# A change to a kernel

A Trainium2 kernel in raw Bass. Each change is traced through the code before it is run; then its result is given, and at the end why.

## The inputs

The reference program's inputs, by name, type and shape:

~~~text
L0_attn_x: float32 [4, 1024, 256]
L0_attn_Wq: float32 [256, 256]
L0_attn_bq: float32 [256]
L0_attn_Wk: float32 [256, 64]
L0_attn_bk: float32 [64]
L0_attn_Wv: float32 [256, 64]
L0_attn_bv: float32 [64]
L0_attn_Wc: float32 [64, 64]
L0_attn_We: float32 [64, 64]
L0_attn_Wo: float32 [256, 256]
L0_attn_bo: float32 [256]
L0_attn_gamma: float32 [256]
L0_attn_beta: float32 [256]
L0_ffn_W_r: float32 [256, 256]
L0_ffn_W_k: float32 [256, 256]
L0_ffn_W_v: float32 [256, 256]
L0_ffn_mu_r: float32 [256]
L0_ffn_mu_k: float32 [256]
~~~

## The kernel

This version passes the check below. Parts that the changes do not touch are left out, as marked.

~~~python
from contextlib import ExitStack
import numpy as np
import concourse.bass as bass
from concourse import mybir
P = 128
ALU = mybir.AluOpType
ACT = mybir.ActivationFunctionType
F32 = mybir.dt.float32
F32R = mybir.dt.float32r
AX_X = mybir.AxisListType.X
LN_EPS = 1e-5
DEN_EPS = 1e-6
def build(nc, x, wq, bq, wk, bk, wv, bv, wc, we, wo, bo, gamma, beta, w_r, w_k, w_v, mu_r, mu_k, out):
    NB, S, D = x.shape
    NC = S // P
    KD = D // P
    G, HD = 4, 16
    KV = G * HD
    HALF = P // 2
    T = NB * P
    XBUF, SLOTS = 3, 6
    assert D == 256 and NB == 4 and KV == wk.shape[1] and NC >= 4
    def chunk_at(dram, n):
        return dram[:, n * P:(n + 1) * P, :].rearrange("b t d -> t b d")
    with ExitStack() as ctx:
        def sb(name, *shape):
            return ctx.enter_context(nc.sbuf_tensor(name, [P, *shape], F32))
        def pair(name, *shape):
            return [sb(f"{name}{i}", *shape) for i in range(2)]
        def sem(name):
            return ctx.enter_context(nc.semaphore(name))
        def bank(name, *shape):
            return ctx.enter_context(nc.psum_tensor(name, [P, *shape], F32))
        def flat(t):
            names = "abcd"[:len(t.shape) - 1]
            return t[:] if len(names) == 1 else t[:].rearrange(f"p {' '.join(names)} -> p ({' '.join(names)})")
        def view(t, start, *shape):
            part = flat(t)[:, start:start + int(np.prod(shape))]
            names = "abcd"[:len(shape)]
            return part.rearrange(f"p ({' '.join(names)}) -> p {' '.join(names)}", **dict(zip(names, shape)))
        ps_z = bank("ps_z", G, 512)
        ps_y = bank("ps_y", 512)
        x0, x1, x2 = bank("ps_x0", 512), bank("ps_x1", 512), bank("ps_x2", 512)
        z0, z1, z2, z3 = (ps_z[:, g, :] for g in range(G))
        ident = sb("ident", P)
# ... lines 46 to 53 left out
        wcT, cewe = sb("wcT", 64), sb("cewe", KV)
        wkv_sb, bkv_bc = sb("wkv_sb", KD, 2 * KV), sb("bkv_bc", 2 * KV)
        bq_col, neg_bq, bq_1 = sb("bq_col", 2), sb("neg_bq", 2), sb("bq_1", 2)
        gamma_bc, beta_bc, bo_bc = sb("gamma_bc", D), sb("beta_bc", D), sb("bo_bc", D)
        mu_r_col, mu_k_col = sb("mu_r_col", KD), sb("mu_k_col", KD)
        wq_sb, wo_sb = sb("wq_sb", KD, 2, P), sb("wo_sb", 2, D)
        wrT, wkT, wvT = sb("wrT", KD, D), sb("wkT", KD, D), sb("wvT", KD, D)
        x_in = [sb(f"x_in{i}", NB, D) for i in range(XBUF)]
        a_tok, abo_tok, xb_tok = pair("a_tok", NB, D), pair("abo_tok", NB, D), pair("xb_tok", NB, D)
        x2_tok = [sb(f"x2_tok{i}", NB, D) for i in range(3)]
        stats0, mv0, rstd0, neg_mean0, nbias0 = sb("stats0", NB, 6), sb("mv0", NB, 2), sb("rstd0", NB), sb("neg_mean0", NB), sb("nbias0", NB)
        aT = sb("aT", KD, T)
        eq, qf = sb("eq", 2, T), pair("qf", 2, T)
        kb, ek, kf = sb("kb", NB, KV), sb("ek", NB, KV), sb("kf", NB, G, 2, HD)
        v_half, v_pad = sb("v_half", NB, 2, KV), pair("v_pad", NB, 2, G, 2, HD)
        kfT = pair("kfT", 2 * NB, 2, HALF)
        ksum = pair("ksum", NB, P)
        prod = sb("prod", 2, T)
        rden, rden_bc = sb("rden", P), pair("rden_bc", NB, 2, P)
        tail = pair("tail", NB, 2, HD)
        state = sb("state", SLOTS, NB, 2, HD)
        probs = pair("probs", G, 2 * P)
        oT = pair("oT", 2, NB, P)
        ka_p, wv_p = ([ctx.enter_context(nc.sbuf_tensor(f"{name}_{part}", [P, *shape], F32R)) for part in ("high", "low")]
                      for name, shape in (("ka", (2, T)), ("wv", (KD, D))))
        s_kd = sem("kf_doubled")
        wr_p = [ctx.enter_context(nc.sbuf_tensor(f"wr_{part}", [P, *(KD, D)], F32R)) for part in ("high", "low")]
        wr_split = sem("wr_split")
        xr_p = [ctx.enter_context(nc.sbuf_tensor(f"xr_{part}", [P, KD, T], F32R)) for part in ("high", "low")]
        s_xrh, s_xrl = sem("xr_high"), sem("xr_low")
        s_kah, s_kal, wv_split = sem("kact_high"), sem("kact_low"), sem("wv_split")
        y_tok, z_tok = sb("y_tok", NB, D), sb("z_tok", NB, D)
        stats1, mv1, rstd1 = sb("stats1", NB, 6), sb("mv1", NB, 2), sb("rstd1", NB)
        neg_mean1, nbias1 = sb("neg_mean1", NB), sb("nbias1", NB)
        s_nb1, s_n1 = sem("nbias1_ready"), sem("y_scaled")
        stats2, mv2, rstd2, neg_mean2, nbias2 = sb("stats2", NB, 6), sb("mv2", NB, 2), sb("rstd2", NB), sb("neg_mean2", NB), sb("nbias2", NB)
        zT, dz = sb("zT", KD, NB, P + 1), sb("dz", KD, NB, P)
        xk, xr = sb("xk", KD, NB, P), sb("xr", KD, NB, P)
# ... lines 92 to 100 left out
        prep_ps, prep_sb, ffn_w_ps, ffn_w_sb = sem("prep_ps"), sem("prep_sb"), sem("ffn_weights_ps"), sem("ffn_weights_ready")
        s_st0, s_rs0, s_nb0, s_a, s_xb, s_ab = (
            sem("stats0_done"), sem("rstd0_done"), sem("nbias0_ready"), sem("a_ready"), sem("xbeta_ready"), sem("abo_ready"))
        s_aT_ps, s_aT, s_q_ps, s_nq, s_eq, s_qf = (
            sem("aT_ps"), sem("aT_ready"), sem("q_ps"), sem("negq"), sem("expq"), sem("qf_ready"))
# ... lines 106 to 109 left out
        s_prod, s_den_ps, s_rden, s_rb_ps, s_rb = (
            sem("prod_ready"), sem("den_ps"), sem("rden_ready"), sem("rdenbc_ps"), sem("rdenbc_ready"))
# ... lines 112 to 115 left out
        s_zT_ps, s_zcar, s_zT, s_dz, s_xk, s_xr = (
            sem("zT_ps"), sem("zshift_ready"), sem("zT_ready"), sem("dz_ready"), sem("xk_ready"), sem("xr_ready"))
        s_last, s_den = sem("last_out_ready"), sem("den_ready")
        s_k_ps, s_rl, s_ka, s_r_ps, s_th, s_v_ps, s_gt, s_out = (
            sem("k_ps"), sem("relu_ready"), sem("kact_ready"), sem("r_ps"), sem("tanh_ready"), sem("v_ps"),
            sem("gated_ready"), sem("out_ready"))
        LAST = NC - 1
        FIRST = LAST - 2
        block = ctx.enter_context(nc.Block())
        kv_loads = [(wk_in[:], wk.rearrange("(k p) n -> p k n", p=P)), (wv_in[:], wv.rearrange("(k p) n -> p k n", p=P))]
        c_loads = [(wc_in[0:64, :], wc), (we_in[0:64, :], we)]
        bias_loads = [(bkv_col[0:64, 0:1], bk.rearrange("(n o) -> n o", o=1)),
                      (bkv_col[0:64, 1:2], bv.rearrange("(n o) -> n o", o=1))]
        q_loads = [(wq_in[:], wq.rearrange("(k p) n -> p k n", p=P))]
# ... lines 130 to 136 left out
        KV_IN, C_IN, BIAS_IN, Q_IN, FFN_IN, ROWS_IN = (
# ... lines 138 to 141 left out
            def load(n):
                if n >= XBUF:
                    sp.wait_ge(s_xb, n - XBUF + 1)
                    sp.wait_ge(s_a, 4 * (n - XBUF) + 4)
                sp.dma_start(x_in[n % XBUF][:], chunk_at(x, n)).then_inc(x_loaded[n % XBUF], 16)
# ... lines 147 to 175 left out
        def _(pool):
            PL = nc.gpsimd
            links = [0]
            def link(ins):
                links[0] += 1
                ins.then_inc(pool_link, 1)
                pool.wait_ge(pool_link, links[0])
            def rstd(dst, mv, done, value):
                PL.tensor_tensor(dst[:], mv[:, :, 1], ln_eps[:], ALU.add).then_inc(done, 1)
                pool.wait_ge(done, value)
                PL.tensor_tensor(dst[:], dst[:], neg_half[:], ALU.pow).then_inc(done, 1)
            def scale_and_bias(n, mv, neg_mean, dst, nbias, stats_done, done, bias_done):
                pool.wait_ge(stats_done, 8 * n + 8)
                PL.tensor_tensor(neg_mean[:], mv[:, :, 0], neg_one[:], ALU.mult).then_inc(bias_done, 1)
                rstd(dst, mv, done, 2 * n + 1)
                pool.wait_ge(done, 2 * n + 2)
                pool.wait_ge(bias_done, 2 * n + 1)
                PL.tensor_tensor(nbias[:], neg_mean[:], dst[:], ALU.mult).then_inc(bias_done, 1)
            def norm_x(n):
                if n >= 1:
                    pool.wait_ge(s_a, 4 * n)
                scale_and_bias(n, mv0, neg_mean0, rstd0, nbias0, s_st0, s_rs0, s_nb0)
            def first_norm(m):
                pool.wait_ge(s_st1, 8 * m + 8)
                if m >= 1:
                    pool.wait_ge(s_x2, 4 * m)
                rstd(rstd1, mv1, s_rs1, 2 * m + 1)
# ... lines 203 to 211 left out
            def second_norm(m):
                if m >= 1:
                    pool.wait_ge(s_z, 4 * m)
                scale_and_bias(m, mv2, neg_mean2, rstd2, nbias2, s_st2, s_rs2, s_nb2)
            def add_bo(n):
                pool.wait_ge(s_a, 4 * n + 4)
                if n >= 2:
                    pool.wait_ge(s_y, 2 * n - 2)
                PL.tensor_tensor(abo_tok[n % 2][:], a_tok[n % 2][:], bo_bc[:].unsqueeze(1).to_broadcast([P, NB, D]),
                                 ALU.add).then_inc(s_ab, 1)
            def add_beta(n):
                if n >= 2:
                    pool.wait_ge(s_x2, 4 * n - 4)
                pool.wait_ge(x_loaded[n % XBUF], x_value(n))
                PL.tensor_tensor(xb_tok[n % 2][:], x_in[n % XBUF][:], beta_bc[:].unsqueeze(1).to_broadcast([P, NB, D]),
                                 ALU.add).then_inc(s_xb, 1)
            def denominator_terms(n):
                pool.wait_ge(s_ks, 4 * n + 4)
                pool.wait_ge(s_qf, 2 * n + 2)
                if n >= 1:
                    pool.wait_ge(s_den_ps, n)
                PL.tensor_tensor(prod[:], qf[n % 2][:], flat(ksum[n % 2]).unsqueeze(1).to_broadcast([P, 2, T]),
                                 ALU.mult).then_inc(s_prod, 1)
            def token_difference(m):
                for k in range(KD):
                    pool.wait_ge(s_zT, 2 * m + k + 1)
                    if m >= 1:
                        pool.wait_ge(s_xr, 2 * m - 1 + k)
                    PL.tensor_tensor(dz[:, k], zT[:, k, :, 1:P + 1], zT[:, k, :, 0:P], ALU.subtract).then_inc(s_dz, 1)
            def finish(m):
                for i in range(2):
                    pool.wait_ge(s_gt, 2 * m + i + 1)
                    if m >= 1:
                        pool.wait_ge(out_stored[i], 16 * m)
                    PL.tensor_tensor(out_tok[:, 2 * i:2 * i + 2, :], tanh_r[:, i].rearrange("p (b d) -> p b d", b=2),
                                     x2_tok[m % 3][:, 2 * i:2 * i + 2, :], ALU.add).then_inc(s_out, 1)
            def low_parts(parts, whole, high, value, done):
                for k in range(KD):
                    pool.wait_ge(high, value + k + 1)
                    PL.tensor_tensor(flat(parts[1])[:, k * T:(k + 1) * T], whole(k),
                                     flat(parts[0])[:, k * T:(k + 1) * T].bitcast(F32), ALU.subtract).then_inc(done, 1)
            def step(c):
                n, m, f = c + 1, c - 1, c - 2
                if f >= 0:
                    token_difference(f)
                if n + 1 < NC:
                    norm_x(n + 1)
                if f >= 0:
                    add_bo(n)
                    first_norm(m)
                    add_beta(n)
                    denominator_terms(n)
                    second_norm(m)
                else:
                    if m >= 0:
                        scale_and_bias(m, mv1, neg_mean1, rstd1, nbias1, s_st1, s_rs1, s_nb1)
                        scale_residual(m)
                    else:
                        pool.wait_ge(s_kf, 2 * n + 2)
                    add_bo(n)
                    if m < 0:
                        add_beta(n)
                        pool.wait_ge(wr_split, 1)
                        PL.tensor_tensor(wr_p[1][:], wrT[:], wr_p[0][:].bitcast(F32), ALU.subtract).then_inc(wr_split, 1)
                    denominator_terms(n)
                    if m >= 0:
                        second_norm(m)
                        add_beta(n)
                    else:
                        pool.wait_ge(wv_split, 1)
                        PL.tensor_tensor(wv_p[1][:], wvT[:], wv_p[0][:].bitcast(F32), ALU.subtract).then_inc(wv_split, 1)
                if f >= 0:
                    finish(f)
            def low_xr(m):
                pool.wait_ge(s_r_ps, 2 * m)
                low_parts(xr_p, lambda k: xr[:, k].rearrange("p b t -> p (b t)"), s_xrh, 2 * (m - FIRST), s_xrl)
            def low_ka(m):
                pool.wait_ge(s_v_ps, 2 * m)
                low_parts(ka_p, lambda k: k_act[:, k, :], s_kah, 2 * m, s_kal)
            def finale(c):
                m, f = c - 1, c - 2
                token_difference(f)
                first_norm(m)
                low_xr(f)
                second_norm(m)
                low_ka(f)
                first_norm(c)
                token_difference(m)
                low_xr(m)
                second_norm(c)
# ... lines 302 to 345 left out
        def _(pe):
# ... lines 347 to 355 left out
            def keys_values(n):
                pe.wait_ge(s_aT, 2 * n + 2)
                for b in range(NB):
                    for k in range(KD):
                        last = mm(x0[:, b * P:(b + 1) * P], aT[:, k, b * P:(b + 1) * P], wkv_sb[:, k, :],
                                  start=(k == 0), stop=(k == KD - 1))
                last.then_inc(s_kv_ps, 1)
            def queries(n, a, bk_):
                for k in range(KD):
                    last = mm(bk_[:, :], wq_sb[:, k, a, :], aT[:, k, :], start=(k == 0), stop=(k == KD - 1))
                last.then_inc(s_q_ps, 1)
            def mix_r_parts(m, i, bk_):
                pe.wait_ge(s_xrh, 2 * (m - FIRST) + 2)
                for b in (2 * i, 2 * i + 1):
                    out = bk_[:, (b % 2) * D:(b % 2 + 1) * D]
                    for k in range(KD):
                        for part in range(2):
                            mm(out, xr_p[0][:, k, b * P:(b + 1) * P], wr_p[part][:, k, :], start=(k == 0 and part == 0), stop=False)
                    if b == 0:
                        pe.wait_ge(s_xrl, 2 * (m - FIRST) + 2)
                    for k in range(KD):
                        last = mm(out, xr_p[1][:, k, b * P:(b + 1) * P], wr_p[0][:, k, :], start=False, stop=(k == KD - 1))
                last.then_inc(s_r_ps, 1)
            def keys_transposed(n):
                pe.wait_ge(s_kf, 2 * n + 2)
                if n >= 1:
                    pe.wait_ge(s_kd, n)
                for b in range(NB):
                    last = tr(x2[:, b * P:(b + 1) * P], kf[:, b, :, :, :], ident[:])
                last.then_inc(s_kT_ps, 1)
# ... lines 386 to 394 left out
            def denominators(n):
                pe.wait_ge(s_prod, n + 1)
                for a in range(2):
                    for b in range(NB):
                        last = mm(x0[32 * b:32 * b + 32, 0:P], head_cols[:, a, :], prod[:, a, b * P:(b + 1) * P],
                                  start=(a == 0), stop=(a == 1), skip_group_check=True)
                last.then_inc(s_den_ps, 1)
# ... lines 402 to 409 left out
            def scores(c, b):
                if b == 0:
                    pe.wait_ge(s_kT, 2 * c + 2)
                    pe.wait_ge(s_qf, 2 * c + 2)
                    if c:
                        pe.wait_ge(s_pr, 8 * c)
                elif b == 1 and c < LAST:
                    pe.wait_ge(s_rb, c + 1)
                else:
                    pe.wait_ge(s_pr, 8 * c + 2 * b)
                for u in range(2):
                    for g in range(G):
                        rows, t0 = slice(32 * g, 32 * g + 32), b * P + HALF * u
                        last = mm(ps_z[:, g, u * P:(u + 1) * P], kfT[c % 2][rows, 2 * b + u, :, :],
                                  qf[c % 2][rows, :, t0:t0 + HALF], start=True, stop=True, skip_group_check=True)
                        if u and g % 2:
                            last.then_inc(s_sc, 1)
            def outputs(c, b):
                if b == 0:
                    pe.wait_ge(s_vp, 4 * c + 4)
                    pe.wait_ge(s_state, 4 * c + 3)
                if c or b:
                    pe.wait_ge(s_oT, 4 * c + b)
                off = (b % 2) * 2 * P
                for u in range(2):
                    slot, t0 = (2 * c + u) % SLOTS, b * P + HALF * u
                    for g in range(G):
                        rows = slice(32 * g, 32 * g + 32)
                        mm(ps_y[rows, off + u * P:off + (u + 1) * P], state[rows, slot, b, :, :],
                           qf[c % 2][rows, :, t0:t0 + HALF], start=(u == 0), stop=False, skip_group_check=True)
                pe.wait_ge(s_pr, 8 * c + 2 * b + 2)
                for u in range(2):
                    for g in range(G):
                        last = mm(ps_y[32 * g:32 * g + 32, off + u * P:off + (u + 1) * P], v_pad[c % 2][:, b, u, g, :, :],
                                  probs[b % 2][:, g, u * P:(u + 1) * P], start=False, stop=True, skip_group_check=True)
                last.then_inc(s_o, 1)
            def out_projection(m, i, bk_):
                for b in (2 * i, 2 * i + 1):
                    pe.wait_ge(s_oT, 4 * m + b + 1)
                    for a in range(2):
                        last = mm(bk_[:, (b % 2) * D:(b % 2 + 1) * D], oT[m % 2][:, a, b, :], wo_sb[:, a, :],
                                  start=(a == 0), stop=(a == 1))
                last.then_inc(s_y_ps, 1)
            def transpose_z(m, bk0, bk1):
                for b in range(NB):
                    pe.wait_ge(s_z, 4 * m + b + 1)
                    for k, bk_ in ((0, bk0), (1, bk1)):
                        last = tr(bk_[:, b * P:(b + 1) * P], z_tok[:, b, k * P:(k + 1) * P], ident[:])
                        if b == NB - 1:
                            last.then_inc(s_zT_ps, 1)
            def mix_k(m, n, bk_):
                for k in range(KD):
                    pe.wait_ge(s_xk, 2 * m + k + 1)
                    last = mm(bk_[:, :], wkT[:, k, n * P:(n + 1) * P], xk[:, k, :, :], start=(k == 0), stop=(k == KD - 1))
                last.then_inc(s_k_ps, 1)
            def mix_r(m, i, bk_):
                pe.wait_ge(s_xr, 2 * m + 2)
                for b in (2 * i, 2 * i + 1):
                    for k in range(KD):
                        last = mm(bk_[:, (b % 2) * D:(b % 2 + 1) * D], xr[:, k, b, :], wrT[:, k, :],
                                  start=(k == 0), stop=(k == KD - 1))
                last.then_inc(s_r_ps, 1)
            def mix_v_parts(m, i, bk_):
                pe.wait_ge(s_kah, 2 * m + 2)
# ... lines 474 to 483 left out
            def ffn_weight(i, bk_):
                for k in range(KD):
                    for n in range(KD):
                        last = tr(bk_[:, (k * KD + n) * P:(k * KD + n + 1) * P], ffn_in[i][:, n, k * P:(k + 1) * P], ident[:])
                last.then_inc(ffn_w_ps, 1)
            def step(c):
# ... lines 490 to 499 left out
                if m >= 0:
                    if f >= 0:
                        pe.wait_ge(s_zT, 2 * f + 2)
                    else:
                        pe.wait_ge(ffn_w_sb, 3)
                    out_projection(m, 0, x1)
                    pe.wait_ge(s_aT, 2 * n + 1)
                    out_projection(m, 1, x2)
                scores(c, 1)
                if m < 0:
                    pe.wait_ge(ffn_w_in, FFN_IN)
                    pe.wait_ge(s_qf, 2)
                    ffn_weight(0, x1)
                keys_values(n)
                if f >= 0:
                    pe.wait_ge(s_y, 2 * m + 1)
                    mix_r(f, 0, x1)
                    pe.wait_ge(s_y, 2 * m + 2)
                    mix_r(f, 1, x2)
                outputs(c, 0)
                scores(c, 2)
                pe.wait_ge(s_kv, 2 * n + 2)
                queries(n, 0, x0)
                if f >= 0:
                    pe.wait_ge(s_th, 2 * f + 1)
                elif m >= 0:
                    pe.wait_ge(s_y, 2 * m + 1)
                else:
                    pe.wait_ge(ffn_w_sb, 1)
                queries(n, 1, x1)
                outputs(c, 1)
                if f >= 0:
                    pe.wait_ge(s_th, 2 * f + 2)
                elif m >= 0:
                    pe.wait_ge(s_y, 2 * m + 2)
                keys_transposed(n)
                state_increments(n)
                scores(c, 3)
                pe.wait_ge(s_qf, 2 * n + 2)
                if f >= 0:
                    mix_k(f, 0, x1)
                    pe.wait_ge(s_tail, n + 1)
                    mix_k(f, 1, x0)
                elif m < 0:
                    ffn_weight(1, x1)
                outputs(c, 2)
                if f >= 0:
                    pe.wait_ge(s_rl, 2 * f + 2)
                else:
                    pe.wait_ge(s_tail, n + 1)
                    if m < 0:
                        pe.wait_ge(ffn_w_sb, 2)
                        ffn_weight(2, x1)
                if f >= 0:
# ... lines 554 to 625 left out
            def keep_busy(count):
                for _ in range(count):
                    mm(z3[:, 0:P], ident[:], ident[:], start=True, stop=True)
# ... lines 629 to 677 left out
        def _(act):
            AC = nc.scalar
            def copy(dst, src, **kw):
                return AC.activation(dst, src, ACT.Copy, **kw)
            def a_out(n, k):
                if n >= 1:
                    act.wait_ge(s_q_ps, 2 * n)
                act.wait_ge(s_aT_ps, 2 * n + k + 1)
                copy(aT[:, k, :], (x2, x0)[k][:, :]).then_inc(s_aT, 1)
            def keys(n):
                act.wait_ge(s_kv, 2 * n + 1)
                if n >= 1:
                    act.wait_ge(s_kf, 2 * n)
                AC.activation(ek[:], kb[:], ACT.Exp).then_inc(s_ek, 1)
                act.wait_ge(s_kv, 2 * n + 2)
                copy(v_half[0:HALF, :, 0, :], v_half[0:HALF, :, 1, :]).then_inc(s_vh, 1)
            def queries(n, a, bk_):
                act.wait_ge(s_q_ps, 2 * n + a + 1)
                if n >= 1:
                    act.wait_ge(s_qf, 2 * n - 1 + a)
                AC.activation(eq[:, a, :], bk_[:, :], ACT.Relu, bias=neg_bq[:, a:a + 1], scale=-1.0).then_inc(s_nq, 1)
                act.wait_ge(s_nq, 2 * n + a + 1)
                AC.activation(eq[:, a, :], eq[:, a, :], ACT.Exp, scale=-1.0).then_inc(s_eq, 1)
            def values(n):
                act.wait_ge(s_kv, 2 * n + 2)
                if n >= 2:
                    act.wait_ge(s_o, 4 * n - 4)
                for j in range(2):
                    for u in range(2):
                        copy(v_pad[n % 2][HALF * j:HALF * j + HALF, :, u, :, j, :],
                             v_half[HALF * u:HALF * u + HALF, :, 1, :].rearrange("p b (g d) -> p b g d", d=HD)
                             ).then_inc(s_vp, 1)
            def double_keys(n):
                act.wait_ge(s_kf, 2 * n + 2)
                copy(kf[:, :, :, 1, :], kf[:, :, :, 0, :]).then_inc(s_kd, 1)
            def state_blocks(n):
                act.wait_ge(s_tail, n + 1)
                for u in range(2):
                    for j in range(2):
                        copy(state[:, (2 * n + 1 + u) % SLOTS, :, j, :], tail[n % 2][:, :, u, :],
                             scale=row_mask[:, j:j + 1]).then_inc(s_state, 1)
            def keys_transposed(n):
                act.wait_ge(s_ks, 4 * n + 4)
                if n >= 2:
                    act.wait_ge(s_sc, 8 * n - 8)
                for j in range(2):
                    copy(kfT[n % 2][:, :, j, :], x2[:, :].rearrange("p (r s) -> p r s", s=HALF),
                         scale=row_mask[:, j:j + 1]).then_inc(s_kT, 1)
            def reciprocals(n):
                act.wait_ge(s_rb_ps, n + 1)
                if n >= 2:
                    act.wait_ge(s_oT, 4 * n - 4)
                copy(rden_bc[n % 2][:].rearrange("p b a t -> p b (a t)"), ps_z[:, :, 0:2 * P]).then_inc(s_rb, 1)
            def normalise_x(n):
                act.wait_ge(x_loaded[n % XBUF], x_value(n))
                act.wait_ge(s_nb0, 2 * n + 2)
                if n >= 2:
                    act.wait_ge(s_aT_ps, 2 * n - 2)
                    act.wait_ge(s_ab, n - 1)
                for b in range(NB):
                    AC.activation(a_tok[n % 2][:, b, :], x_in[n % XBUF][:, b, :], ACT.Identity, bias=nbias0[:, b:b + 1],
                                  scale=rstd0[:, b:b + 1]).then_inc(s_a, 1)
            def normalise_y(m):
                act.wait_ge(s_nb1, 2 * m + 2)
                for b in range(NB):
                    AC.activation(y_tok[:, b, :], y_tok[:, b, :], ACT.Identity, bias=nbias1[:, b:b + 1],
                                  scale=rstd1[:, b:b + 1]).then_inc(s_n1, 1)
            def normalise_z(m):
                act.wait_ge(s_nb2, 2 * m + 2)
                if m >= 1:
                    act.wait_ge(s_zT_ps, 2 * m)
                for b in range(NB):
                    AC.activation(z_tok[:, b, :], x2_tok[m % 3][:, b, :], ACT.Identity, bias=nbias2[:, b:b + 1],
                                  scale=rstd2[:, b:b + 1]).then_inc(s_z, 1)
            def shift_z(m, bk0, bk1):
                if m >= 1:
                    act.wait_ge(s_xr, 2 * m)
                copy(zT[:, :, :, 0], zT[:, :, :, P]).then_inc(s_zcar, 1)
                act.wait_ge(s_zcar, m + 1)
                for k, bk_ in ((0, bk0), (1, bk1)):
                    act.wait_ge(s_zT_ps, 2 * m + k + 1)
                    copy(zT[:, k, :, 1:P + 1], bk_[:, :].rearrange("p (b t) -> p b t", b=NB)).then_inc(s_zT, 1)
            def channel_k(m, n, bk_, parts=False):
                act.wait_ge(s_k_ps, 2 * m + n + 1)
                if m >= 1:
                    act.wait_ge(s_v_ps, 2 * m)
                AC.activation(k_act[:, n, :], bk_[:, :], ACT.Relu).then_inc(s_rl, 1)
                act.wait_ge(s_rl, 2 * m + n + 1)
                AC.activation(k_act[:, n, :], k_act[:, n, :], ACT.Square).then_inc(s_ka, 1)
                if parts:
                    act.wait_ge(s_ka, 2 * m + n + 1)
                    copy(ka_p[0][:, n, :], k_act[:, n, :]).then_inc(s_kah, 1)
            def gate_r(m, i, bk_):
                act.wait_ge(s_r_ps, 2 * m + i + 1)
                if m >= 1:
                    act.wait_ge(s_out, 2 * m - 1 + i)
                AC.activation(tanh_r[:, i, :], bk_[:, :], ACT.Tanh, scale=0.5).then_inc(s_th, 1)
            def high_part(parts, whole, ready, value, done, ks=range(KD)):
                for k in ks:
                    act.wait_ge(ready, value + k + 1)
                    copy(flat(parts[0])[:, k * T:(k + 1) * T], whole(k)).then_inc(done, 1)
            def step(c):
                n, m, f = c + 1, c - 1, c - 2
                if f >= 0:
                    shift_z(f, x0, x1)
                a_out(n, 0)
                reciprocals(c)
                a_out(n, 1)
                if c == 0:
                    act.wait_ge(ffn_w_ps, 1)
                    copy(flat(wrT), x1[:, :]).then_inc(ffn_w_sb, 1)
                if n + 1 < NC:
                    normalise_x(n + 1)
                keys(n)
                if f >= 0:
                    gate_r(f, 0, x1)
                if c == 1:
                    normalise_y(m)
                double_keys(n)
                if c == 0:
                    act.wait_ge(ffn_w_sb, 1)
                    copy(flat(wr_p[0]), flat(wrT)).then_inc(wr_split, 1)
                if f >= 0:
                    gate_r(f, 1, x2)
                queries(n, 0, x0)
                queries(n, 1, x1)
                values(n)
                state_blocks(n)
                if c == 0:
                    act.wait_ge(ffn_w_ps, 2)
                    copy(flat(wkT), x1[:, :]).then_inc(ffn_w_sb, 1)
                if f >= 0:
                    channel_k(f, 0, x1, True)
                    channel_k(f, 1, x0, True)
                if c == 0:
                    act.wait_ge(ffn_w_ps, 3)
                    copy(flat(wvT), x1[:, :], scale=0.5).then_inc(ffn_w_sb, 1)
                    act.wait_ge(ffn_w_sb, 3)
                    copy(flat(wv_p[0]), flat(wvT)).then_inc(wv_split, 1)
                keys_transposed(n)
                if m >= 0:
                    normalise_z(m)
            def high_xr(m):
                act.wait_ge(s_r_ps, 2 * m)
                high_part(xr_p, lambda k: xr[:, k].rearrange("p b t -> p (b t)"), s_xr, 2 * m, s_xrh)
            def finale(c):
                m, f = c - 1, c - 2
                act.wait_ge(s_rb_ps, c + 1)
                act.wait_ge(s_oT, 4 * c - 4)
                for b, bk_ in ((0, ps_y), (1, x2), (2, x0), (3, x1)):
                    copy(rden_bc[c % 2][:, b].rearrange("p a t -> p (a t)"), bk_[:, 0:2 * P]).then_inc(s_rb, 1)
                shift_z(f, x0, x1)
                high_xr(f)
                channel_k(f, 0, z0, True)
                channel_k(f, 1, z1, True)
                gate_r(f, 0, z2)
                gate_r(f, 1, z3)
                normalise_z(m)
                shift_z(m, x0, x2)
# ... lines 837 to 883 left out
        def _(dve):
            V = nc.vector
            def row_stats(src, stats, done, value, rows):
                for b in rows:
                    V.bn_stats(stats[:, b, :], src[:, b, :]).then_inc(done, 1)
            def row_means(stats, mv, done, value):
                dve.wait_ge(done, value + NB)
                V.memset(wait_carrier[:], 0.0)
                for b in range(NB):
                    V.bn_aggr(mv[:, b, :], stats[:, b, :]).then_inc(done, 1)
            def norm_x(n):
                dve.wait_ge(x_loaded[n % XBUF], x_value(n))
                if n >= 1:
                    dve.wait_ge(s_nb0, 2 * n)
                row_stats(x_in[n % XBUF], stats0, s_st0, 8 * n, range(NB))
                row_means(stats0, mv0, s_st0, 8 * n)
            def keys_values(n):
                dve.wait_ge(s_kv_ps, n + 1)
                if n >= 1:
                    dve.wait_ge(s_vp, 4 * n)
                    dve.wait_ge(s_dS_ps, n)
                kv = x0[:, :].rearrange("p (b n) -> p b n", b=NB)
                bias = bkv_bc[:].unsqueeze(1).to_broadcast([P, NB, 2 * KV])
                V.tensor_tensor(kb[:], kv[:, :, 0:KV], bias[:, :, 0:KV], ALU.add).then_inc(s_kv, 1)
                V.tensor_tensor(v_half[:, :, 1, :], kv[:, :, KV:2 * KV], bias[:, :, KV:2 * KV], ALU.add).then_inc(s_kv, 1)
# ... lines 909 to 916 left out
            def queries(n, a, bk_):
                dve.wait_ge(s_eq, 2 * n + a + 1)
                V.scalar_tensor_tensor(out=qf[n % 2][:, a, :], in0=bk_[:, :], scalar=bq_1[:, a:a + 1],
                                       in1=eq[:, a, :], op0=ALU.add, op1=ALU.max).then_inc(s_qf, 1)
# ... lines 921 to 928 left out
            def states(n):
                dve.wait_ge(s_dS_ps, n + 1)
                V.tensor_tensor(tail[n % 2][:], x0[:, 0:NB * 2 * HD].rearrange("p (b u d) -> p b u d", b=NB, u=2),
                                tail[(n - 1) % 2][:, :, 1:2, :].to_broadcast([P, NB, 2, HD]), ALU.add).then_inc(s_tail, 1)
# ... lines 933 to 939 left out
            def prepare_denominators():
                dve.wait_ge(s_ks, 4)
                dve.wait_ge(s_qf, 2)
                V.tensor_tensor(prod[:], qf[0][:], flat(ksum[0]).unsqueeze(1).to_broadcast([P, 2, T]),
                                ALU.mult).then_inc(s_prod, 1)
            def mask(c, b):
                if c or b >= 2:
                    dve.wait_ge(s_o, 4 * c + b - 1)
                dve.wait_ge(s_sc, 8 * c + 2 * b + 2)
                V.tensor_tensor(probs[b % 2][:].rearrange("p g (r s) -> p g r s", s=HALF),
                                ps_z[:, :, 0:2 * P].rearrange("p g (r s) -> p g r s", s=HALF),
                                causal[:].unsqueeze(1).unsqueeze(1).to_broadcast([P, G, 4, HALF]),
                                ALU.mult).then_inc(s_pr, 2)
            def divide(c, b):
                dve.wait_ge(s_o, 4 * c + b + 1)
                if b == 0:
                    dve.wait_ge(s_rb, c + 1)
                    if c >= 2:
                        dve.wait_ge(s_y_ps, 2 * c - 2)
                elif c == LAST:
                    dve.wait_ge(s_rb, c + b + 1)
                off = (b % 2) * 2 * P
                V.tensor_tensor(oT[c % 2][:, :, b, :].rearrange("p a (u s) -> p a u s", u=2),
                                ps_y[:, off:off + 2 * P].rearrange("p (u a s) -> p a u s", u=2, a=2),
                                rden_bc[c % 2][:, b, :, :].rearrange("p a (u s) -> p a u s", u=2), ALU.mult).then_inc(s_oT, 1)
            def add_residual(m, i, bk_):
                if i == 0:
                    dve.wait_ge(s_ab, m + 1)
                    if m >= 1:
                        dve.wait_ge(s_x2, 4 * m)
                        dve.wait_ge(s_rs1, 2 * m)
                dve.wait_ge(s_y_ps, 2 * m + i + 1)
                V.tensor_tensor(y_tok[:, 2 * i:2 * i + 2, :], bk_[:, :].rearrange("p (b d) -> p b d", b=2),
                                abo_tok[m % 2][:, 2 * i:2 * i + 2, :], ALU.add).then_inc(s_y, 1)
                dve.wait_ge(s_y, 2 * m + i + 1)
                row_stats(y_tok, stats1, s_st1, 8 * m, (2 * i, 2 * i + 1))
                if i == 1:
                    row_means(stats1, mv1, s_st1, 8 * m)
            def centre(m):
                dve.wait_ge(s_st1, 8 * m + 8)
                for b in range(NB):
                    V.scalar_tensor_tensor(out=y_tok[:, b, :], in0=y_tok[:, b, :], scalar=mv1[:, b, 0:1], in1=gamma_bc[:],
                                           op0=ALU.subtract, op1=ALU.mult).then_inc(s_t, 1)
            def second_residual(m):
                dve.wait_ge(s_rs1, 2 * m + 2)
                dve.wait_ge(s_xb, m + 1)
                if m >= 3:
                    dve.wait_ge(s_out, 2 * m - 4)
                    dve.wait_ge(s_z, 4 * m - 8)
                for b in range(NB):
                    dve.wait_ge(s_t, 4 * m + b + 1)
                    V.scalar_tensor_tensor(out=x2_tok[m % 3][:, b, :], in0=y_tok[:, b, :], scalar=rstd1[:, b:b + 1],
                                           in1=xb_tok[m % 2][:, b, :], op0=ALU.mult, op1=ALU.add).then_inc(s_x2, 1)
# ... lines 993 to 999 left out
            def token_shift(m, k, dst, mu, done, read):
                if m >= 1:
                    dve.wait_ge(read, 2 * m)
                dve.wait_ge(s_dz, 2 * m + k + 1)
                V.scalar_tensor_tensor(out=dst[:, k], in0=dz[:, k], scalar=mu[:, k:k + 1],
                                       in1=zT[:, k, :, 0:P], op0=ALU.mult, op1=ALU.add).then_inc(done, 1)
            def token_difference(m):
                for k in range(KD):
                    dve.wait_ge(s_zT, 2 * m + k + 1)
                    V.tensor_tensor(dz[:, k], zT[:, k, :, 1:P + 1], zT[:, k, :, 0:P], ALU.subtract).then_inc(s_dz, 1)
            for_k, for_r = (xk, mu_k_col, s_xk, s_k_ps), (xr, mu_r_col, s_xr, s_r_ps)
            def gate(m, i, bk_):
                dve.wait_ge(s_th, 2 * m + i + 1)
                dve.wait_ge(s_v_ps, 2 * m + i + 1)
                V.scalar_tensor_tensor(out=tanh_r[:, i, :], in0=tanh_r[:, i, :], scalar=1.0, in1=bk_[:, :],
                                       op0=ALU.add, op1=ALU.mult).then_inc(s_gt, 1)
            def step(c):
# ... lines 1017 to 1030 left out
                keys_values(n)
                centre(m)
                key_features(n)
                second_residual(m)
                divide(c, 0)
                mask(c, 2)
                queries(n, 0, x0)
                token_shift(f, 0, *for_k)
                token_shift(f, 1, *for_k)
                queries(n, 1, x1)
                divide(c, 1)
                states(n)
                key_sums(n)
                second_stats(m)
                mask(c, 3)
                divide(c, 2)
# ... lines 1047 to 1052 left out
            def low_part(m, n):
                dve.wait_ge(s_kah, 2 * m + n + 1)
                if m >= 1:
                    dve.wait_ge(s_v_ps, 2 * m)
                V.tensor_tensor(ka_p[1][:, n, :], k_act[:, n, :], ka_p[0][:, n, :].bitcast(F32), ALU.subtract).then_inc(s_kal, 1)
# ... lines 1058 to 1135 left out
            def norm_x_scale(n):
                dve.wait_ge(s_st0, 8 * n + 8)
                dve.wait_ge(s_rs0, 2 * n + 2)
                for b in range(NB):
                    V.tensor_scalar(a_tok[n % 2][:, b, :], x_in[n][:, b, :], mv0[:, b, 0:1], rstd0[:, b:b + 1], ALU.subtract,
                                    ALU.mult).then_inc(s_a, 1)
# ... lines 1142 to 1160 left out
_INS = ['L0_attn_x', 'L0_attn_Wq', 'L0_attn_bq', 'L0_attn_Wk', 'L0_attn_bk', 'L0_attn_Wv', 'L0_attn_bv', 'L0_attn_Wc',
        'L0_attn_We', 'L0_attn_Wo', 'L0_attn_bo', 'L0_attn_gamma', 'L0_attn_beta', 'L0_ffn_W_r', 'L0_ffn_W_k',
        'L0_ffn_W_v', 'L0_ffn_mu_r', 'L0_ffn_mu_k']
def kernel(**inputs):
# ... lines 1165 to 1170 left out
    for name in _INS:
        a = _np.ascontiguousarray(inputs[name])
        arrays[f"in_{name}_dram"] = a
        args.append(nc.dram_tensor(f"in_{name}_dram", a.shape, _mybir.dt.from_np(a.dtype), kind="ExternalInput").ap())
    args.append(nc.dram_tensor("out_dram", inputs['L0_attn_x'].shape, _mybir.dt.float32, kind="ExternalOutput").ap())
# ... lines 1176 to 1179 left out
~~~

## The check

Each version is built for the chip and then run in the instruction-level simulator with its race detector on. The run must end, and the outputs must be finite and agree with the reference within bounds. A version can fail by a data race, a semaphore race, a deadlock, NaN or inf, wrong values, a read of memory that it has not written, or a refusal by the build. The simulator fills memory that was never written with NaN and refuses most reads of bytes that still belong to an earlier tile.

## Change 1, to the kernel above

~~~diff
--- before.py
+++ after.py
@@ -57,7 +57,7 @@
         gamma_bc, beta_bc, bo_bc = sb("gamma_bc", D), sb("beta_bc", D), sb("bo_bc", D)
         mu_r_col, mu_k_col = sb("mu_r_col", KD), sb("mu_k_col", KD)
         wq_sb, wo_sb = sb("wq_sb", KD, 2, P), sb("wo_sb", 2, D)
-        wrT, wkT, wvT = sb("wrT", KD, D), sb("wkT", KD, D), sb("wvT", KD, D)
+        wkT = sb("wkT", KD, D)
         x_in = [sb(f"x_in{i}", NB, D) for i in range(XBUF)]
         a_tok, abo_tok, xb_tok = pair("a_tok", NB, D), pair("abo_tok", NB, D), pair("xb_tok", NB, D)
         x2_tok = [sb(f"x2_tok{i}", NB, D) for i in range(3)]
@@ -68,7 +68,7 @@
         v_half, v_pad = sb("v_half", NB, 2, KV), pair("v_pad", NB, 2, G, 2, HD)
         kfT = pair("kfT", 2 * NB, 2, HALF)
         ksum = pair("ksum", NB, P)
-        prod = sb("prod", 2, T)
+        prod = eq
         rden, rden_bc = sb("rden", P), pair("rden_bc", NB, 2, P)
         tail = pair("tail", NB, 2, HD)
         state = sb("state", SLOTS, NB, 2, HD)
@@ -77,12 +77,17 @@
         ka_p, wv_p = ([ctx.enter_context(nc.sbuf_tensor(f"{name}_{part}", [P, *shape], F32R)) for part in ("high", "low")]
                       for name, shape in (("ka", (2, T)), ("wv", (KD, D))))
         s_kd = sem("kf_doubled")
-        wr_p = [ctx.enter_context(nc.sbuf_tensor(f"wr_{part}", [P, *(KD, D)], F32R)) for part in ("high", "low")]
-        wr_split = sem("wr_split")
-        xr_p = [ctx.enter_context(nc.sbuf_tensor(f"xr_{part}", [P, KD, T], F32R)) for part in ("high", "low")]
-        s_xrh, s_xrl = sem("xr_high"), sem("xr_low")
+        wq_p, wr_p, wk_p = ([ctx.enter_context(nc.sbuf_tensor(f"{name}_{part}", [P, *shape], F32R)) for part in ("high", "low")]
+                               for name, shape in (("wq", (KD, 2, P)), ("wr", (KD, D)), ("wk", (KD, D))))
+        wq_split, wr_split, wk_split = sem("wq_split"), sem("wr_split"), sem("wk_split")
+        aT_p, shift_p = ([ctx.enter_context(nc.sbuf_tensor(f"{name}_{part}", [P, KD, T], F32R)) for part in ("high", "low")]
+                         for name in ("aT", "shift"))
+        xr_p = xk_p = shift_p
+        s_aTh, s_aTl, s_xrh, s_xrl, s_xkh, s_xkl = (
+            sem("aT_high"), sem("aT_low"), sem("xr_high"), sem("xr_low"), sem("xk_high"), sem("xk_low"))
         s_kah, s_kal, wv_split = sem("kact_high"), sem("kact_low"), sem("wv_split")
-        y_tok, z_tok = sb("y_tok", NB, D), sb("z_tok", NB, D)
+        y_tok, z_tok = sb("y_tok", NB, D), a_tok
+        wrT, wvT = view(y_tok, 0, KD, D), view(y_tok, KD * D, KD, D)
         stats1, mv1, rstd1 = sb("stats1", NB, 6), sb("mv1", NB, 2), sb("rstd1", NB)
         neg_mean1, nbias1 = sb("neg_mean1", NB), sb("nbias1", NB)
         s_nb1, s_n1 = sem("nbias1_ready"), sem("y_scaled")
@@ -120,7 +125,6 @@
             sem("k_ps"), sem("relu_ready"), sem("kact_ready"), sem("r_ps"), sem("tanh_ready"), sem("v_ps"),
             sem("gated_ready"), sem("out_ready"))
         LAST = NC - 1
-        FIRST = LAST - 2
         block = ctx.enter_context(nc.Block())
         kv_loads = [(wk_in[:], wk.rearrange("(k p) n -> p k n", p=P)), (wv_in[:], wv.rearrange("(k p) n -> p k n", p=P))]
         c_loads = [(wc_in[0:64, :], wc), (we_in[0:64, :], we)]
@@ -257,9 +261,17 @@
                 if n + 1 < NC:
                     norm_x(n + 1)
                 if f >= 0:
+                    if f >= 1:
+                        pool.wait_ge(s_k_ps, 2 * f)
+                    low_parts(xr_p, lambda k: xr[:, k].rearrange("p b t -> p (b t)"), s_xrh, 2 * f, s_xrl)
+                    first_norm(m)
                     add_bo(n)
-                    first_norm(m)
+                    if f >= 1:
+                        pool.wait_ge(s_q_ps, 2 * n)
+                    low_parts(aT_p, lambda k: aT[:, k, :], s_aTh, 2 * n - 4, s_aTl)
                     add_beta(n)
+                    pool.wait_ge(s_r_ps, 2 * f + 2)
+                    low_parts(xk_p, lambda k: xk[:, k].rearrange("p b t -> p (b t)"), s_xkh, 2 * f, s_xkl)
                     denominator_terms(n)
                     second_norm(m)
                 else:
@@ -271,6 +283,8 @@
                     add_bo(n)
                     if m < 0:
                         add_beta(n)
+                        pool.wait_ge(wq_split, 1)
+                        PL.tensor_tensor(wq_p[1][:], wq_sb[:], wq_p[0][:].bitcast(F32), ALU.subtract).then_inc(wq_split, 1)
                         pool.wait_ge(wr_split, 1)
                         PL.tensor_tensor(wr_p[1][:], wrT[:], wr_p[0][:].bitcast(F32), ALU.subtract).then_inc(wr_split, 1)
                     denominator_terms(n)
@@ -280,11 +294,13 @@
                     else:
                         pool.wait_ge(wv_split, 1)
                         PL.tensor_tensor(wv_p[1][:], wvT[:], wv_p[0][:].bitcast(F32), ALU.subtract).then_inc(wv_split, 1)
+                        pool.wait_ge(wk_split, 1)
+                        PL.tensor_tensor(wk_p[1][:], wkT[:], wk_p[0][:].bitcast(F32), ALU.subtract).then_inc(wk_split, 1)
                 if f >= 0:
                     finish(f)
             def low_xr(m):
                 pool.wait_ge(s_r_ps, 2 * m)
-                low_parts(xr_p, lambda k: xr[:, k].rearrange("p b t -> p (b t)"), s_xrh, 2 * (m - FIRST), s_xrl)
+                low_parts(xr_p, lambda k: xr[:, k].rearrange("p b t -> p (b t)"), s_xrh, 2 * m, s_xrl)
             def low_ka(m):
                 pool.wait_ge(s_v_ps, 2 * m)
                 low_parts(ka_p, lambda k: k_act[:, k, :], s_kah, 2 * m, s_kal)
@@ -292,6 +308,7 @@
                 m, f = c - 1, c - 2
                 token_difference(f)
                 first_norm(m)
+                pool.wait_ge(s_k_ps, 2 * f)
                 low_xr(f)
                 second_norm(m)
                 low_ka(f)
@@ -364,15 +381,34 @@
                 for k in range(KD):
                     last = mm(bk_[:, :], wq_sb[:, k, a, :], aT[:, k, :], start=(k == 0), stop=(k == KD - 1))
                 last.then_inc(s_q_ps, 1)
+            def query_parts(n, a, bk_):
+                pe.wait_ge(s_aTh, 2 * n - 2)
+                for k in range(KD):
+                    for part in range(2):
+                        mm(bk_[:, :], wq_p[part][:, k, a, :], aT_p[0][:, k, :], start=(k == 0 and part == 0), stop=False)
+                pe.wait_ge(s_aTl, 2 * n - 2)
+                for k in range(KD):
+                    last = mm(bk_[:, :], wq_p[0][:, k, a, :], aT_p[1][:, k, :], start=False, stop=(k == KD - 1))
+                last.then_inc(s_q_ps, 1)
+            def mix_k_parts(m, n, bk_):
+                cols = slice(n * P, (n + 1) * P)
+                for k in range(KD):
+                    pe.wait_ge(s_xkh, 2 * m + k + 1)
+                    for part in range(2):
+                        mm(bk_[:, :], wk_p[part][:, k, cols], xk_p[0][:, k, :], start=(k == 0 and part == 0), stop=False)
+                for k in range(KD):
+                    pe.wait_ge(s_xkl, 2 * m + k + 1)
+                    last = mm(bk_[:, :], wk_p[0][:, k, cols], xk_p[1][:, k, :], start=False, stop=(k == KD - 1))
+                last.then_inc(s_k_ps, 1)
             def mix_r_parts(m, i, bk_):
-                pe.wait_ge(s_xrh, 2 * (m - FIRST) + 2)
+                pe.wait_ge(s_xrh, 2 * m + 2)
                 for b in (2 * i, 2 * i + 1):
                     out = bk_[:, (b % 2) * D:(b % 2 + 1) * D]
                     for k in range(KD):
                         for part in range(2):
                             mm(out, xr_p[0][:, k, b * P:(b + 1) * P], wr_p[part][:, k, :], start=(k == 0 and part == 0), stop=False)
                     if b == 0:
-                        pe.wait_ge(s_xrl, 2 * (m - FIRST) + 2)
+                        pe.wait_ge(s_xrl, 2 * m + 2)
                     for k in range(KD):
                         last = mm(out, xr_p[1][:, k, b * P:(b + 1) * P], wr_p[0][:, k, :], start=False, stop=(k == KD - 1))
                 last.then_inc(s_r_ps, 1)
@@ -454,7 +490,7 @@
                 for b in range(NB):
                     pe.wait_ge(s_z, 4 * m + b + 1)
                     for k, bk_ in ((0, bk0), (1, bk1)):
-                        last = tr(bk_[:, b * P:(b + 1) * P], z_tok[:, b, k * P:(k + 1) * P], ident[:])
+                        last = tr(bk_[:, b * P:(b + 1) * P], z_tok[m % 2][:, b, k * P:(k + 1) * P], ident[:])
                         if b == NB - 1:
                             last.then_inc(s_zT_ps, 1)
             def mix_k(m, n, bk_):
@@ -513,20 +549,28 @@
                 keys_values(n)
                 if f >= 0:
                     pe.wait_ge(s_y, 2 * m + 1)
-                    mix_r(f, 0, x1)
+                    pe.wait_ge(wr_split, 2)
+                    mix_r_parts(f, 0, x1)
                     pe.wait_ge(s_y, 2 * m + 2)
-                    mix_r(f, 1, x2)
+                    mix_r_parts(f, 1, x2)
                 outputs(c, 0)
                 scores(c, 2)
                 pe.wait_ge(s_kv, 2 * n + 2)
-                queries(n, 0, x0)
+                if f >= 0:
+                    pe.wait_ge(wq_split, 2)
+                    query_parts(n, 0, x0)
+                else:
+                    queries(n, 0, x0)
                 if f >= 0:
                     pe.wait_ge(s_th, 2 * f + 1)
                 elif m >= 0:
                     pe.wait_ge(s_y, 2 * m + 1)
                 else:
                     pe.wait_ge(ffn_w_sb, 1)
-                queries(n, 1, x1)
+                if f >= 0:
+                    query_parts(n, 1, x1)
+                else:
+                    queries(n, 1, x1)
                 outputs(c, 1)
                 if f >= 0:
                     pe.wait_ge(s_th, 2 * f + 2)
@@ -537,9 +581,10 @@
                 scores(c, 3)
                 pe.wait_ge(s_qf, 2 * n + 2)
                 if f >= 0:
-                    mix_k(f, 0, x1)
+                    pe.wait_ge(wk_split, 2)
+                    mix_k_parts(f, 0, x1)
                     pe.wait_ge(s_tail, n + 1)
-                    mix_k(f, 1, x0)
+                    mix_k_parts(f, 1, x0)
                 elif m < 0:
                     ffn_weight(1, x1)
                 outputs(c, 2)
@@ -695,6 +740,7 @@
                 act.wait_ge(s_q_ps, 2 * n + a + 1)
                 if n >= 1:
                     act.wait_ge(s_qf, 2 * n - 1 + a)
+                    act.wait_ge(s_den_ps, n)
                 AC.activation(eq[:, a, :], bk_[:, :], ACT.Relu, bias=neg_bq[:, a:a + 1], scale=-1.0).then_inc(s_nq, 1)
                 act.wait_ge(s_nq, 2 * n + a + 1)
                 AC.activation(eq[:, a, :], eq[:, a, :], ACT.Exp, scale=-1.0).then_inc(s_eq, 1)
@@ -744,10 +790,11 @@
                                   scale=rstd1[:, b:b + 1]).then_inc(s_n1, 1)
             def normalise_z(m):
                 act.wait_ge(s_nb2, 2 * m + 2)
+                act.wait_ge(s_ab, min(m + 3, NC))
                 if m >= 1:
                     act.wait_ge(s_zT_ps, 2 * m)
                 for b in range(NB):
-                    AC.activation(z_tok[:, b, :], x2_tok[m % 3][:, b, :], ACT.Identity, bias=nbias2[:, b:b + 1],
+                    AC.activation(z_tok[m % 2][:, b, :], x2_tok[m % 3][:, b, :], ACT.Identity, bias=nbias2[:, b:b + 1],
                                   scale=rstd2[:, b:b + 1]).then_inc(s_z, 1)
             def shift_z(m, bk0, bk1):
                 if m >= 1:
@@ -783,9 +830,14 @@
                 a_out(n, 0)
                 reciprocals(c)
                 a_out(n, 1)
+                if f >= 0:
+                    if f >= 1:
+                        act.wait_ge(s_k_ps, 2 * f)
+                    high_part(xr_p, lambda k: xr[:, k].rearrange("p b t -> p (b t)"), s_xr, 2 * f, s_xrh)
+                    high_part(aT_p, lambda k: aT[:, k, :], s_aT, 2 * n, s_aTh)
                 if c == 0:
                     act.wait_ge(ffn_w_ps, 1)
-                    copy(flat(wrT), x1[:, :]).then_inc(ffn_w_sb, 1)
+                    copy(wrT[:].rearrange("p a b -> p (a b)"), x1[:, :]).then_inc(ffn_w_sb, 1)
                 if n + 1 < NC:
                     normalise_x(n + 1)
                 keys(n)
@@ -796,11 +848,17 @@
                 double_keys(n)
                 if c == 0:
                     act.wait_ge(ffn_w_sb, 1)
-                    copy(flat(wr_p[0]), flat(wrT)).then_inc(wr_split, 1)
+                    copy(flat(wq_p[0]), flat(wq_sb)).then_inc(wq_split, 1)
+                    copy(flat(wr_p[0]), wrT[:].rearrange("p a b -> p (a b)")).then_inc(wr_split, 1)
                 if f >= 0:
                     gate_r(f, 1, x2)
                 queries(n, 0, x0)
+                if f >= 0:
+                    act.wait_ge(s_r_ps, 2 * f + 2)
+                    high_part(xk_p, lambda k: xk[:, k].rearrange("p b t -> p (b t)"), s_xk, 2 * f, s_xkh, (0,))
                 queries(n, 1, x1)
+                if f >= 0:
+                    high_part(xk_p, lambda k: xk[:, k].rearrange("p b t -> p (b t)"), s_xk, 2 * f, s_xkh, (1,))
                 values(n)
                 state_blocks(n)
                 if c == 0:
@@ -811,10 +869,12 @@
                     channel_k(f, 1, x0, True)
                 if c == 0:
                     act.wait_ge(ffn_w_ps, 3)
-                    copy(flat(wvT), x1[:, :], scale=0.5).then_inc(ffn_w_sb, 1)
+                    copy(wvT[:].rearrange("p a b -> p (a b)"), x1[:, :], scale=0.5).then_inc(ffn_w_sb, 1)
                     act.wait_ge(ffn_w_sb, 3)
-                    copy(flat(wv_p[0]), flat(wvT)).then_inc(wv_split, 1)
+                    copy(flat(wv_p[0]), wvT[:].rearrange("p a b -> p (a b)")).then_inc(wv_split, 1)
                 keys_transposed(n)
+                if c == 0:
+                    copy(flat(wk_p[0]), flat(wkT)).then_inc(wk_split, 1)
                 if m >= 0:
                     normalise_z(m)
             def high_xr(m):
@@ -827,6 +887,7 @@
                 for b, bk_ in ((0, ps_y), (1, x2), (2, x0), (3, x1)):
                     copy(rden_bc[c % 2][:, b].rearrange("p a t -> p (a t)"), bk_[:, 0:2 * P]).then_inc(s_rb, 1)
                 shift_z(f, x0, x1)
+                act.wait_ge(s_k_ps, 2 * f)
                 high_xr(f)
                 channel_k(f, 0, z0, True)
                 channel_k(f, 1, z1, True)
@@ -964,6 +1025,9 @@
                                 rden_bc[c % 2][:, b, :, :].rearrange("p a (u s) -> p a u s", u=2), ALU.mult).then_inc(s_oT, 1)
             def add_residual(m, i, bk_):
                 if i == 0:
+                    if m == 0:
+                        dve.wait_ge(wr_split, 2)
+                        dve.wait_ge(wv_split, 2)
                     dve.wait_ge(s_ab, m + 1)
                     if m >= 1:
                         dve.wait_ge(s_x2, 4 * m)
@@ -1034,9 +1098,9 @@
                 second_residual(m)
                 divide(c, 0)
                 mask(c, 2)
-                queries(n, 0, x0)
                 token_shift(f, 0, *for_k)
                 token_shift(f, 1, *for_k)
+                queries(n, 0, x0)
                 queries(n, 1, x1)
                 divide(c, 1)
                 states(n)
~~~

### Trace

1. Hunks in the diff's order.
- `wrT`, `wvT` lose their own tensors; `wkT` stays.
- `prod` becomes `eq`.
- New F32R pairs: `wq_p`, `wk_p`, `aT_p`. `xr_p` and `xk_p` share `shift_p`. New semaphores: `wq_split`, `wk_split`, `s_aTh`, `s_aTl`, `s_xkh`, `s_xkl`.
- `z_tok` becomes the pair `a_tok`; `wrT`, `wvT` become the two halves of `y_tok`. `FIRST` goes.
- Pool step, `f >= 0`: low parts of xr, aT and xk; `first_norm` moves before `add_bo`. Step 0: low parts of wq and wk.
- Pool `low_xr` and finale: counts start from 0, with a wait on `s_k_ps`.
- PE: `query_parts`, `mix_k_parts`, new counts in `mix_r_parts`, `z_tok[m % 2]`, and calls to the parts in `step`.
- ACT: a `s_den_ps` wait in `queries`, a `s_ab` wait in `normalise_z`, high parts in `step`, weight splits at c = 0, a finale wait.
- DVE: `add_residual(0)` waits for both splits; `token_shift` moves before `queries(n, 0, x0)`.

2. Space. Removed: wrT and wvT 4096 bytes, prod 4096, z_tok 4096, in all 12288. Added: wq_p 4096, wk_p 4096, aT_p 8192, in all 16384. The growth is 4096 bytes per partition. Several tensors are declared in omitted lines, so the total cannot be formed.

3. `prod = eq`. Can prod overwrite eq while DVE still reads it? `denominator_terms(n)` waits for `s_qf` 2n+2, which is both DVE reads of eq. Can ACT overwrite prod before PE reads it? `act.wait_ge(s_den_ps, n)` precedes the Relu. At c = 0, n = 1, it asks for 1, the denominators of chunk 0. `reciprocals(c)` earlier in the same ACT step already waits on `s_rb_ps`, which comes after the denominators, so this wait adds no cycle. Closed.

4. `wrT` and `wvT` inside `y_tok`. ACT writes them at c = 0, and the split reads end with Pool's increments to 2. The first printed overwrite is `add_residual(0)`, behind `dve.wait_ge(wr_split, 2)` and `dve.wait_ge(wv_split, 2)`. Whether a staging view also lies in y_tok is in omitted lines. The printed accesses close.

5. `z_tok = a_tok`. `normalise_z(m)` runs in step c = m+1 and writes a_tok[m % 2], which last held chunk m+2. Its two readers are the transposes, observed by `a_out(m+2, k)` in the same ACT step, and `add_bo(m+2)`, observed by `s_ab` m+3. For m = 0 this is 3, and Pool's step 1 runs `add_bo(2)` ahead of `second_norm(0)`, so there is no cycle. The next overwrite is `normalise_x(m+4)` in step m+2, after `shift_z(m)` has seen `s_zT_ps` 2m+2. For the last chunk the `min` gives NC. Closed.

6. `shift_p` shared by xr and xk. The xk high part waits for `s_r_ps` 2f+2, after the PE reads of xr. The next xr high part waits for `s_k_ps` 2f, after the reads of xk. Pool's low parts carry the same two waits. The counts for f = 0 are: xr high increments to 2, Pool asks for `s_xrh` 1 and 2, and PE asks for 2. For f = 1 they reach and ask for 4. xk likewise: `s_xkh` 1 and 2, `s_xkl` 1 and 2. Closed.

7. Who raises `s_aTh`, and to what? The only increment is `high_part(aT_p, lambda k: aT[:, k, :], s_aT, 2 * n, s_aTh)` in ACT's `step`, under `if f >= 0`. `high_part` loops over two k and does `then_inc(done, 1)` for each, so two per call. The `2 * n` there is the base of the wait on `s_aT`, not of the increment. The first call is at c = 2: f = 0, n = 3. After it `s_aTh` is 2. After c = 3 it would be 4. In general after step c it stands at 2(c - 1) = 2n - 4.

8. What do the waiters ask for? Pool in step c = 2 calls `low_parts(aT_p, lambda k: aT[:, k, :], s_aTh, 2 * n - 4, s_aTl)`. With n = 3 the base is 2, and `pool.wait_ge(high, value + k + 1)` asks for 3 at k = 0 and 4 at k = 1. Only 2 exists. PE's `query_parts(3, 0, x0)` asks `pe.wait_ge(s_aTh, 2 * n - 2)`, which is 4, then `s_aTl` 4.

9. Could another increment close the gap, for instance a split of chunk 2? That chunk is handled at c = 1, where f = -1, and the added ACT and Pool lines both stand under `f >= 0`. Omitted lines are unchanged, and `s_aTh` and `aT_p` are names new in this diff, so an omitted line does not raise them. The base 2n - 4 suits a first split at n = 2, but the first is at n = 3.

10. Could ACT run ahead to c = 3 and bring the count to 4? After `s_aTh` = 2, ACT meets `normalise_x`, `keys(3)`, `gate_r(0, 0, x1)` and so on, then `queries(3, 0, x0)`, which waits for `s_q_ps` 2·3+1 = 7. That increment is on the last matmul of `query_parts(3, 0, x0)`. PE is held before its first matmul by `s_aTh` >= 4. The next `high_part` on aT lies beyond this wait in ACT's program order. With NC = 4, c = 2 is also the last `step` call, so no such increment remains.

11. Is the path certain to be reached? `assert ... NC >= 4` makes LAST at least 3. `aT_p` is first filled in step c = 2, and Pool's own wait for 3 comes with n = c+1 printed in its `step`. Pool halts there, so `s_aTl` stays 0 and `add_beta(3)`, `denominator_terms(3)` and `second_norm(1)` are never issued. PE's definition of n is in omitted lines, but its neighbouring `keys_values(n)` and `queries(n, ...)` use n for the chunk after c, as ACT's do. Even if PE passed the first wait, `s_aTl` would hold it.

12. Remaining places. The `token_shift` move on DVE lets xk be written before `queries(n, 0)`; ACT's high xk needs `s_xk` and `s_r_ps`, so the move fits. `first_norm(m)` before `add_bo(n)` needs `s_st1` 8m+8 from DVE's residual of chunk m, which rests on `s_ab` m+1 from an earlier step; no cycle. ACT's wk split at c = 0 reads wkT after `act.wait_ge(ffn_w_sb, 3)`. The subtractions on Pool use SBUF operands only, as that engine requires.

13. Weighing. The space total and the staging views stay open, but nothing printed shows a fault there. The counts on `s_aTh` are wrong by one chunk on every schedule. Pool waits for 3, PE waits for 4, and ACT, the only raiser, waits for PE with the count at 2. The forecast is that the run stops for ever in step c = 2.

Verdict before the run: it deadlocks (chance of passing: 3 in 100).

### Result

The version deadlocked.

~~~text
DeadlockException: Deadlock detected!
simulate(): machine quiescent with 23 timeline(s) still parked — deadlock:
  core 0 I-1275: parked on SemWait { wait: SyncWait { sync_type: semaphore, id: 104, ant_name: Some("aT_high"), wait_mode: sem_ge_imm, wait_value: Some(4), wait_reg: None }, receive_overhead_ns: 29 }
  core 0 I-293: parked on SemWait { wait: SyncWait { sync_type: semaphore, id: 104, ant_name: Some("aT_high"), wait_mode: sem_ge_imm, wait_value: Some(3), wait_reg: None }, receive_overhead_ns: 35 }
  core 0 I-3279: parked on SemWait { wait: SyncWait { sync_type: semaphore, id: 143, ant_name: Some("q_ps"), wait_mode: sem_ge_imm, wait_value: Some(7), wait_reg: None }, receive_overhead_ns: 4 }
  core 0 I-4138: parked on SemWait { wait: SyncWait { sync_type: semaphore, id: 145, ant_name: Some("expq"), wait_mode: sem_ge_imm, wait_value: Some(7), wait_reg: None }, receive_overhead_ns: 7 }
[cut]
~~~

## Trying a fix

Steps 7 to 10 found it. The parked waits are Pool's `aT_high` 3 and PE's 4, against a count of 2; ACT's `q_ps` 7 and DVE's `expq` 7 follow. The message is cut. The first split is at n = 3, so three bases, including `s_aTl`, drop by 2.

~~~diff
--- before.py
+++ after.py
@@ -269,5 +269,5 @@
                     if f >= 1:
                         pool.wait_ge(s_q_ps, 2 * n)
-                    low_parts(aT_p, lambda k: aT[:, k, :], s_aTh, 2 * n - 4, s_aTl)
+                    low_parts(aT_p, lambda k: aT[:, k, :], s_aTh, 2 * n - 6, s_aTl)
                     add_beta(n)
                     pool.wait_ge(s_r_ps, 2 * f + 2)
@@ -383,9 +383,9 @@
                 last.then_inc(s_q_ps, 1)
             def query_parts(n, a, bk_):
-                pe.wait_ge(s_aTh, 2 * n - 2)
+                pe.wait_ge(s_aTh, 2 * n - 4)
                 for k in range(KD):
                     for part in range(2):
                         mm(bk_[:, :], wq_p[part][:, k, a, :], aT_p[0][:, k, :], start=(k == 0 and part == 0), stop=False)
-                pe.wait_ge(s_aTl, 2 * n - 2)
+                pe.wait_ge(s_aTl, 2 * n - 4)
                 for k in range(KD):
                     last = mm(bk_[:, :], wq_p[0][:, k, a, :], aT_p[1][:, k, :], start=False, stop=(k == KD - 1))
~~~

At n = 3 Pool now asks for 1 and 2, and PE asks for 2 of each part; at n = 4 these become 3, 4 and 4, matching two increments per call. Reuse of `aT_p` stays guarded by `s_q_ps` 2n. The sharing of eq, a_tok and shift_p closes in the printed lines. A staging view in y_tok or a hidden order in omitted lines could still fail, but that risk looks small. Chance of passing: 88 in 100.

The patched version passed the check.

The run confirms that the three new bases let the check finish with values in bounds; the patched version was not run on a chip. The patch cures the fault: each wait names the halves of the current chunk, and no wait, overlap or part of the change is given up. No run tested the Pool line or either PE line alone. The forecast's doubt about staging views and hidden order was a guess at left-out lines.

## Why change 1 failed

The deciding rule comes from the code: a wait for at least a count passes only when increments that add up to that count can come before it. Before the change there was no `s_aTh`: `queries` read `aT` itself, behind the wait of `keys_values` on `s_aT`, 2n + 2, whose count includes the early chunks too. A chip would hang too (not run), since the Trainium skill's page on debugging hangs lists unsatisfiable semaphore waits as a cause.

The trace in hindsight. The verdict before the run was right. Steps 7 and 8 decided it and hold, and step 10 showed why ACT cannot make up the missing increments.

Step 11 took PE's n from its neighbours because its definition is left out; PE's parked wait bears it out. Step 10's remark on the last `step` call assumed NC = 4 and left-out calls, but the cycle does not need it. The patched version leaves the aliases of steps 3 to 6 alone and passed, which settles the doubts on space and on staging views for the build and the simulator.

To carry over. When a count is written as an offset from the chunk index, find the first step in which the guarded increment runs, put that step's chunk index into every waiter, and compare each count with the increments that can come before that wait passes.
